# A change to a kernel

A Trainium2 kernel in raw Bass. Each change is traced through the code before it is run; then its result is given, and at the end why.

## The inputs

From the reference program:

~~~python
kernel_name = 'mk_prb_d2_jaxref_r4_91a37f'
~~~

The reference program's inputs, by name, type and shape:

~~~text
L0_attn_x: float32 [1, 4096, 256]
L0_attn_Wq: float32 [1024, 256]
L0_attn_Wk: float32 [1024, 256]
L0_attn_Wv: float32 [1024, 256]
L0_attn_Wo: float32 [256, 1024]
L0_attn_Wg: float32 [16, 256]
L0_attn_Wb: float32 [16, 256]
L0_attn_cq_w: float32 [1024, 1, 4]
L0_attn_cq_b: float32 [1024]
L0_attn_ck_w: float32 [1024, 1, 4]
L0_attn_ck_b: float32 [1024]
L0_attn_cv_w: float32 [1024, 1, 4]
L0_attn_cv_b: float32 [1024]
L0_ffn_router_w: float32 [16, 256]
L0_ffn_router_bias: float32 [16]
L0_ffn_up_proj: float32 [16, 256, 128]
L0_ffn_gate_proj: float32 [16, 256, 128]
L0_ffn_down_proj: float32 [16, 128, 256]
L0_ffn_sh_gate: float32 [256, 256]
L0_ffn_sh_up: float32 [256, 256]
L0_ffn_sh_down: float32 [256, 256]
L1_attn_Wq: float32 [256, 256]
L1_attn_bq: float32 [256]
L1_attn_Wk: float32 [256, 256]
L1_attn_bk: float32 [256]
L1_attn_Wv: float32 [256, 256]
L1_attn_bv: float32 [256]
L1_attn_Wo: float32 [256, 256]
L1_attn_bo: float32 [256]
L1_ffn_router_prob: float32 [4, 512, 4]
L1_ffn_norm_w: float32 [256]
L1_ffn_norm_b: float32 [256]
L1_ffn_q_w: float32 [256, 256]
L1_ffn_q_b: float32 [256]
L1_ffn_k_w: float32 [256, 256]
L1_ffn_k_b: float32 [256]
L1_ffn_v_w: float32 [256, 256]
L1_ffn_v_b: float32 [256]
L1_ffn_o_w: float32 [256, 256]
L1_ffn_o_b: float32 [256]
~~~

## The kernel

This version passes the check below. Parts that the changes do not touch are left out, as marked.

~~~python
from contextlib import ExitStack
import numpy as np
import concourse.bass as bass
from concourse import mybir
F32 = mybir.dt.float32
F16 = mybir.dt.float16
U32 = mybir.dt.uint32
ALU = mybir.AluOpType
ACT = mybir.ActivationFunctionType
AX = mybir.AxisListType
P = 128
T = 4096
D = 256
KC = D // P
NT = T // P
BLK = 512
NB = T // BLK
H0, KD = 16, 64
NPAIR = H0 * KD // P
C = 64
NCH = T // C
CPB = BLK // C
# ... lines 23 to 28 left out
HF = 8
DF = D // HF
# ... lines 31 to 35 left out
def shape_constants():
# ... lines 37 to 61 left out
    at = 0
    for name, a in parts.items():
        CONST_COLS[name] = (at, at + a.shape[1])
        at += a.shape[1]
    return np.ascontiguousarray(np.concatenate(list(parts.values()), 1).astype(np.float32))
# ... lines 67 to 71 left out
def wait_apart(eng, g, *waits):
    values = [eng.to_reg(value) for _, value in waits]
    eng.wait_ge(g.const_in, 16)
    for (sem, _), value in zip(waits, values):
        eng.wait_ge(sem, value)
def phase_norm_router(nc, g, ctx):
    def sb(name, shape, dt=F32):
        return ctx.enter_context(nc.sbuf_tensor(name, shape, dt))
    def ps(name, shape):
        return ctx.enter_context(nc.psum_tensor(name, shape, F32))
    sems = []
    def sem(name):
        sems.append(ctx.enter_context(nc.semaphore(name)))
        return sems[-1]
    G = BLK // P
# ... lines 87 to 106 left out
    both = sb("both", [P, G, NE])
# ... lines 108 to 131 left out
    def _(sp):
# ... lines 133 to 142 left out
        sp.wait_ge(cts_d, NB)
# ... lines 144 to 152 left out
    def _(dve):
# ... lines 154 to 163 left out
        def normalise(i):
            dve.wait_ge(rstd_d, i + 1)
            dve.wait_ge(xt_d, i * G)
            for r in range(G):
                v.tensor_scalar(xn[:, r, :], x_all[:, bass.ds(i * G + r, 1), :].rearrange("p a d -> p (a d)"),
                                mean_var[:, r, 0:1], rstd[:, r:r + 1], ALU.subtract, ALU.mult).then_inc(xn_d, 1)
# ... lines 170 to 173 left out
        def route(i):
# ... lines 175 to 186 left out
            v.reciprocal(share[:], total[:]).then_inc(wt_d, 1)
            dve.wait_ge(wt_d, i * 5 + 3)
            v.tensor_scalar(weight[:, :, 0], share[:], 0.5, None, ALU.mult).then_inc(wt_d, 1)
            dve.wait_ge(wt_d, i * 5 + 4)
            v.tensor_tensor(weight[:, :, 1], weight[:, :, 0], gap_e[:], ALU.mult).then_inc(wt_d, 1)
            dve.wait_ge(wt_d, i * 5 + 5)
            for r in range(G):
                v.tensor_scalar(first[:, r, :], g.c("iota"), top_f[:, r, 0:1], weight[:, r, 0:1],
                                ALU.is_equal, ALU.mult).then_inc(first_d, 1)
            dve.wait_ge(ct_d, i)
            for r in range(G):
                v.tensor_scalar(both[:, r, :], g.c("iota"), top_f[:, r, 1:2], weight[:, r, 1:2],
                                ALU.is_equal, ALU.mult).then_inc(first_d, 1)
# ... lines 200 to 203 left out
        with dve.Fori(0, NB - 1) as i:
# ... lines 205 to 208 left out
        add_bias(NB - 1)
        route(NB - 1)
        zg, zb = z_gates[:, :, 0:NPAIR], z_gates[:, :, NPAIR:]
        dve.wait_ge(z_d, NB)
        v.scalar_tensor_tensor(z_abs[:], zg, -1.0, zg, ALU.mult, ALU.max).then_inc(tail_v, 1)
# ... lines 214 to 218 left out
        v.reciprocal(g.beta[:], b_exp[:]).then_inc(tail_v, 1)
# ... lines 220 to 224 left out
    def _(pool):
        po = nc.gpsimd
        po.memset(g.minus_half[:], -0.5).then_inc(eps_d, 1)
        with pool.Fori(0, NB) as i:
# ... lines 229 to 233 left out
            po.tensor_copy(g.xn_t[:, :, bass.ds(i * BLK, BLK)].rearrange("p c (r t) -> p c r t", r=G),
                           xn_t[:].rearrange("p r c t -> p c r t")).then_inc(kept_d, 1)
    @block.scalar
    def _(act):
        a = nc.scalar
        def stage(i):
            act.wait_ge(lin_d, i)
            act.wait_ge(kept_d, i)
            for r in range(G):
                act.wait_ge(xt_d, i * G + (r + 1))
                a.activation(xn_t[:, r], p_xt[r][:, 0:D].rearrange("p (c t) -> p c t", c=KC), ACT.Copy).then_inc(stage_d, 1)
            act.wait_ge(lin_d, i + 1)
            a.activation(z_gates[:, bass.ds(i * CPB, CPB), :], p_gates[:, 0:CPB * 2 * NPAIR].rearrange("p (c n) -> p c n", c=CPB),
                         ACT.Copy).then_inc(z_d, 1)
# ... lines 248 to 250 left out
        def combine(i):
            act.wait_ge(ct_d, i + 1)
            a.activation(combine_t[:, bass.ds(i * BLK, BLK)], p_combine[0:NE, :], ACT.Copy).then_inc(cts_d, 1)
        stage(0)
        with act.Fori(0, NB - 1) as i:
# ... lines 256 to 258 left out
        exponential(NB - 1)
        combine(NB - 1)
# ... lines 261 to 266 left out
    def _(pe):
# ... lines 268 to 270 left out
        def products(i):
# ... lines 272 to 279 left out
            for r in range(G):
# ... lines 281 to 283 left out
                for q in range(P // C):
                    at = (r * (P // C) + q) * 2 * NPAIR
                    for h in range(2):
                        for c in range(KC):
                            last = te.matmul(p_gates[h * C:(h + 1) * C, at:at + 2 * NPAIR], xn_t[:, r, c, q * C:(q + 1) * C],
# ... lines 289 to 297 left out
        with pe.Fori(0, NB - 1) as i:
            products(i + 1)
            combine(i)
        combine(NB - 1)
# ... lines 302 to 307 left out
def phase_projections(nc, g, ctx):
    def sb(name, shape, dt=F32):
        return ctx.enter_context(nc.sbuf_tensor(name, shape, dt))
    def ps(name):
        return ctx.enter_context(nc.psum_tensor(name, [P, 512], F32))
    sems = []
    def sem(name):
        sems.append(ctx.enter_context(nc.semaphore(name)))
        return sems[-1]
# ... lines 317 to 322 left out
    raw = sb("raw", [P, RING, HALO + BLK])
    tails = sb("tails", [P, PROJ, HALO])
    conv = sb("conv", [P, RING, BLK])
# ... lines 326 to 328 left out
    square = sb("square", [P, 2, BLK])
    norm = sb("norm", [P, NPAIR, BLK])
# ... lines 331 to 341 left out
    def done(b, j):
        return b * PROJ + (j + 1)
    def blocks(engine, one):
        one(0)
        with engine.Fori(0, NB - 1) as i:
            one(i + 1)
    @block.sync
    def _(sp):
        sp.dma_start(conv_w[:], g.given["conv_w"][:, :, :, :]).then_inc(conv_in, 16)
        sp.dma_start(conv_b[:], g.given["conv_b"][:, :, :]).then_inc(conv_in, 16)
        def one(b):
            for n, name in enumerate("kqv"):
                if n == KEYS:
                    sp.wait_ge(key_d, b * NPAIR + NPAIR)
                else:
                    sp.wait_ge(done_d, done(b, (n + 1) * NPAIR - 1))
# ... lines 358 to 360 left out
        for n in range(3):
            sp.wait_ge(stored[n], 16 * NB)
    @block.tensor
    def _(pe):
        te = nc.tensor
        pe.wait_ge(g.proj_in, 16 * 3)
        def one(b):
            for j in range(PROJ):
                n, p = divmod(j, NPAIR)
                pe.wait_ge(raw_d, reused(b, j))
                for c in range(KC):
                    last = te.matmul(p_proj[j % RING][:], g.proj_w_sb[:, n, c, p * P:(p + 1) * P], g.xn_t[:, c, bass.ds(b * BLK, BLK)],
# ... lines 373 to 381 left out
    def _(act):
        a = nc.scalar
        act.wait_ge(scaled, 2)
        def one(b):
            for j in range(PROJ):
                n, p = divmod(j, NPAIR)
# ... lines 388 to 391 left out
                a.activation(raw[:, j % RING, HALO:], p_proj[j % RING][:], ACT.Copy).then_inc(raw_d, 1)
                if SQUARE_AT <= j < NPAIR + SQUARE_AT:
                    k = j - SQUARE_AT
                    act.wait_ge(norm_d, b * NPAIR + (k - 1) if k >= 2 else b * NPAIR)
                    act.wait_ge(done_d, done(b, k))
# ... lines 397 to 404 left out
    def _(dve):
        v = nc.vector
        dve.wait_ge(conv_in, 32)
        v.tensor_scalar(conv_w[:, QUERIES], conv_w[:, QUERIES], KD ** -0.5, None, ALU.mult).then_inc(scaled, 1)
        v.tensor_scalar(conv_b[:, QUERIES], conv_b[:, QUERIES], KD ** -0.5, None, ALU.mult).then_inc(scaled, 1)
        dve.wait_ge(scaled, 2)
        def one(b):
            for j in range(PROJ):
                n, p = divmod(j, NPAIR)
# ... lines 414 to 416 left out
                dve.wait_ge(raw_d, done(b, j))
                for tap in range(HALO):
                    if tap:
                        dve.wait_ge(conv_d, (b * PROJ + j) * (HALO - 1) + tap)
                    rows, cols = conv[:, j % RING, :], raw[:, j % RING, tap:tap + BLK]
                    w = conv_w[:, n, p, tap:tap + 1]
                    if tap < HALO - 1:
                        v.scalar_tensor_tensor(rows, cols, w, rows, ALU.mult, ALU.add).then_inc(conv_d, 1)
                    else:
                        chunks = "p (c t) -> p c t"
                        v.scalar_tensor_tensor(qkv[:, n, :, p, :], cols.rearrange(chunks, t=C), w, rows.rearrange(chunks, t=C),
                                               ALU.mult, ALU.add).then_inc(done_d, 1)
# ... lines 429 to 435 left out
    def _(pool):
        po = nc.gpsimd
        po.memset(tails[:], 0.0).then_inc(cleared, 1)
        pool.wait_ge(cleared, 1)
        def one(b):
            for j in range(PROJ):
                wait_apart(pool, g, (tail_d, b * PROJ + j), (done_d, reused(b, j)))
                po.tensor_copy(raw[:, j % RING, 0:HALO], tails[:, j, :]).then_inc(halo_d, 1)
                wait_apart(pool, g, (raw_d, done(b, j)), (halo_d, b * PROJ + (j + 1)))
                po.tensor_copy(tails[:, j, :], raw[:, j % RING, BLK:]).then_inc(tail_d, 1)
                for k in range(2 * (j - INVERT_AT), min(2 * (j - INVERT_AT) + 2, NPAIR)) if j >= INVERT_AT else ():
                    pool.wait_ge(rec_d, b + 1)
                    po.tensor_tensor(qkv[:, KEYS, :, k, :], qkv[:, KEYS, :, k, :], norm[:, k, :].rearrange("p (c t) -> p c t", t=C),
                                     ALU.mult).then_inc(key_d, 1)
        blocks(pool, one)
def phase_delta_experts(nc, g, ctx):
    def sb(name, shape, dt=F32):
        return ctx.enter_context(nc.sbuf_tensor(name, shape, dt))
    def ps(name, shape=None):
        return ctx.enter_context(nc.psum_tensor(name, shape or [P, NPAIR, C], F32))
    sems = []
    def sem(name):
        sems.append(ctx.enter_context(nc.semaphore("d_" + name)))
        return sems[-1]
    W = [P, NPAIR, C]
# ... lines 461 to 474 left out
    inv = sb("inv", W)
# ... lines 476 to 500 left out
    res_d, ress_d, w_d, u_d, udec_d, o_d, ocp_d = (sem(s) for s in ("res", "ress", "w", "u", "udec", "o", "ocp"))
# ... lines 502 to 514 left out
    class Counts:
        def __init__(self, eng, m, loads, group, q):
# ... lines 517 to 519 left out
            self.older = None if q is None else keep(m - 1)
            self.level = [keep(m * NL + n) for n in range(NL + 1)]
            self.loads = keep(loads * (16 * LOADS))
            self.pairs = None if q is None else keep(group * (STEPS // 2) + q // 2)
            self.paired = None if q is None else keep(group * (STEPS // 2) + q // 2 + 1)
# ... lines 525 to 533 left out
    def work_at(at):
        at, c = divmod(at, KC)
        if at < 2:
            return at, 0, c
        if at == 3 * UNITS - 1:
            return 2, UNITS - 1, c
        u, part = divmod(at + 1, 3)
        return part, u - (part == 2), c
    def unit_at(at, after):
        at -= after * KC
        part, u, c = work_at(at) if at >= 0 else (None, None, None)
# ... lines 545 to 552 left out
    def _(sp):
# ... lines 554 to 568 left out
        def group(i, last):
            each_step = NE // SHARES // STEPS
            for q in range(STEPS):
# ... lines 572 to 576 left out
                sp.wait_ge(o_d, i * STEPS + (q + 1))
# ... lines 578 to 582 left out
    def _(pe):
# ... lines 584 to 591 left out
        def of(buffer, r=None):
            if r is None:
                return lambda p, hs: buffer[hs, p, :]
            return lambda p, hs: buffer[hs, r, p, :]
        def experts(i, at):
            part, u, c = work_at(at)
# ... lines 598 to 614 left out
        def one(n, r, prepare, through):
# ... lines 616 to 624 left out
            def level_b(k):
                if prepare:
                    wait_apart(pe, g, (rows_d, n.now), (inv1_d, n.now), (up_d, n.level[k - 1]), (step_d, n.level[k]))
                    if k < NL:
                        for p, hs in heads():
                            last = te.matmul(p_low[hs, p, :], inv[hs, p, :], step[hs, p, :], start=False, stop=k == NL - 1, skip_group_check=True)
# ... lines 631 to 633 left out
                if prepare:
                    each(p_up, of(step), of(inv)).then_inc(upmm_d, 1)
# ... lines 636 to 657 left out
            if through:
# ... lines 659 to 662 left out
                last.then_inc(o_d, 1)
# ... lines 664 to 668 left out
            if prepare:
                wait_apart(pe, g, (att_d, n.now), (inv1_d, n.now))
                for p, hs in heads():
                    last = te.matmul(p_low[hs, p, :], inv[hs, p, :], g.c("eye_c")[hs, :], start=p == 0, stop=False, skip_group_check=True)
# ... lines 673 to 689 left out
    def _(act):
        a = nc.scalar
        act.wait_ge(cleared, 3)
        def one(n, r, prepare, through):
# ... lines 694 to 698 left out
            def after(at):
                u = unit_at(at, 0)
                if u is not None:
# ... lines 702 to 704 left out
            def copy_low(k):
                if prepare:
                    act.wait_ge(lowmm_d, n.level[k + 1])
                    a.activation(inv_low[:], p_low[:], ACT.Copy).then_inc(lowc_d, 1)
# ... lines 709 to 722 left out
            if through:
                act.wait_ge(res_d, n.last)
                a.activation(resid[:], p_a[:], ACT.Copy).then_inc(ress_d, 1)
# ... lines 726 to 728 left out
            if prepare:
# ... lines 730 to 732 left out
                a.activation(k_row[:, r], p_up[:], ACT.Copy).then_inc(rows_d, 1)
            fill(1)
            if through:
                act.wait_ge(proj_d, n.pairs)
                act.wait_ge(o_d, n.last)
                a.activation(o_t[:, s], p_a[:], ACT.Copy).then_inc(ocp_d, 1)
# ... lines 739 to 748 left out
            if through and s == 1:
                act.wait_ge(proj_d, n.paired)
                a.activation(g.attn_tok[:, bass.ds(n.group * (STEPS // 2) + n.q // 2, 1), :].rearrange("p a d -> p (a d)"),
                             p_b[:].rearrange("p n t -> p (n t)")[:, 0:D], ACT.Copy).then_inc(tok_d, 1)
            fill(1)
            if n.q == STEPS - 1:
                act.wait_ge(down_d, n.group * UNITS + UNITS)
                a.activation(g.xn_t[:, :, bass.ds(n.group * SUB, SUB)], p_out[:], ACT.Copy).then_inc(acc_d, 1)
        chunks(act, one)
    @block.vector
    def _(dve):
# ... lines 760 to 762 left out
        def one(n, r, prepare, through):
# ... lines 764 to 768 left out
            def after(at):
                u = unit_at(at, 1)
                if u is not None:
                    h = act_h[:, u % 2, :]
                    dve.wait_ge(tanh_d, n.group * UNITS + (u + 1))
                    v.scalar_tensor_tensor(h, h, 1.0, p_gu[u % 2][:, 0, :], ALU.add, ALU.mult).then_inc(silu_d, 1)
                    dve.wait_ge(silu_d, n.group * UNITS + (u + 1))
                    v.tensor_tensor(h, h, p_gu[u % 2][:, 1, :], ALU.mult).then_inc(glu_d, 1)
            if prepare:
# ... lines 778 to 785 left out
                v.scalar_tensor_tensor(k_g[:, r], k_t[:, r], -1.0, grow[:, r, :, 0:C], ALU.mult, ALU.mult).then_inc(kg_d, 1)
            fill(1)
            if prepare:
                dve.wait_ge(kk_d, n.now)
                dve.wait_ge(relb_d, n.now)
                v.tensor_tensor(upper[:], p_half[:], upper[:], ALU.mult).then_inc(upper_d, 1)
            fill(2)
            if prepare:
                if through:
                    dve.wait_ge(o_d, n.older)
                dve.wait_ge(rel_d, n.now)
                dve.wait_ge(qk_d, n.now)
                v.tensor_tensor(qk[:, r], p_low[:], rel[:, r, :, 1:], ALU.mult).then_inc(att_d, 1)
            fill(1)
            if through:
                dve.wait_ge(udec_d, n.older)
                dve.wait_ge(w_d, n.last)
                v.tensor_tensor(u[:], p_b[:], per_pair(g.beta, n.m - 1), ALU.mult).then_inc(u_d, 1)
# ... lines 804 to 812 left out
            for k in range(1, NL + 1):
                if prepare:
                    dve.wait_ge(half_d, n.level[k])
                    v.tensor_tensor(step[:], p_half[:], over_pairs(masks[:, k - 1, :]), ALU.mult).then_inc(step_d, 1)
                fill(2)
                if prepare:
# ... lines 819 to 825 left out
                    v.tensor_tensor(inv[:] if k < NL else inv_fin[:, r], inv[:], p_up[:], ALU.add).then_inc(up_d, 1)
# ... lines 827 to 830 left out
    def _(pool):
        po = nc.gpsimd
# ... lines 833 to 836 left out
        def one(n, r, prepare, through):
# ... lines 838 to 842 left out
            def after(at):
                i = n.group
                u = unit_at(at, 1)
                if u is not None:
# ... lines 847 to 851 left out
                    po.tensor_tensor(hidden[:, u % 2, :], act_h[:, u % 2, :], share[:, u // SHARES % 2, u % SHARES, :] if u < NE else half[:],
                                     ALU.mult).then_inc(hid_d, 1)
            if through:
                pool.wait_ge(state_d, n.last)
                po.tensor_tensor(state_dec[:], state[:], spread(grow[:, s, :, C:C + 1], W), ALU.mult).then_inc(sdec_d, 1)
            if prepare:
                pool.wait_ge(half_d, n.level[0])
                pool.wait_ge(rel_d, n.now)
                po.tensor_tensor(upper[:], rel[:, r, :, 0:C], per_pair(g.beta, n.m), ALU.mult).then_inc(relb_d, 1)
            fill(1)
            if prepare:
                pool.wait_ge(up_d, n.level[0])
                pool.wait_ge(upper_d, n.now)
                po.tensor_tensor(inv[:], upper[:], over_pairs(g.c("couples")), ALU.mult).then_inc(off_d, 1)
                pool.wait_ge(off_d, n.now)
                po.tensor_tensor(inv[:], over_pairs(g.c("eye_c")), inv[:], ALU.subtract).then_inc(inv1_d, 1)
            fill(2)
            fill(2)
            if through:
                pool.wait_ge(u_d, n.last)
                po.tensor_tensor(u_dec[:], u[:], spread(rel[:, s, :, C:C + 1], W), ALU.mult).then_inc(udec_d, 1)
            fill(1)
            if prepare:
                pool.wait_ge(grow_d, n.now)
                pool.wait_ge(qk_d, n.now)
                po.tensor_tensor(q_t[:, r], q_t[:, r], grow[:, r, :, 1:], ALU.mult).then_inc(qg_d, 1)
            fill(PLACES - 6)
        chunks(pool, one)
def phase_second_norm(nc, g, ctx):
    def sb(name, shape, dt=F32):
        return ctx.enter_context(nc.sbuf_tensor(name, shape, dt))
    def ps(name):
        return ctx.enter_context(nc.psum_tensor(name, [P, 512], F32))
    sems = []
    def sem(name):
        sems.append(ctx.enter_context(nc.semaphore("s_" + name)))
        return sems[-1]
# ... lines 889 to 921 left out
    zeros = sb("zeros", [P, BLK], F16)
# ... lines 923 to 928 left out
        sem(n) for n in ("moe", "tok", "half", "x1", "st1", "mv1", "ve1", "rs1", "xn1", "st2", "mv2", "ve2", "rs2", "z"))
    xnt_d, xns_d, zt_d, zs_d, kv_d, q_d, qk_d, v_d = (sem(n) for n in ("xnt", "xns", "zt", "zs", "kv", "q", "qk", "v"))
    kpre_d, vone_d, kmin_d, kexp_d, kf_d, sum_d, acc_d, qmin_d, qmax_d, qexp_d, qf_d = (
        sem(n) for n in ("kpre", "vone", "kmin", "kexp", "kf", "sum", "acc", "qmin", "qmax", "qexp", "qf"))
# ... lines 933 to 954 left out
    def _(sp):
# ... lines 956 to 964 left out
        def one(a, b):
            if a is not None:
                sp.wait_ge(half_d, a.free)
                sp.dma_start(x_in[:, a.r, :], g.given["x"][bass.ds(a.t * P, P), :]).then_inc(x_d[a.r], 16)
            if b is not None:
# ... lines 970 to 983 left out
    def _(pool):
        po = nc.gpsimd
# ... lines 986 to 988 left out
        def one(a, b):
# ... lines 990 to 995 left out
            if a is not None:
# ... lines 997 to 1003 left out
            if b is not None:
# ... lines 1005 to 1013 left out
    def _(pe):
        te = nc.tensor
        pe.wait_ge(w_in, 16 * LOADS)
        def one(a, b):
            if a is not None:
# ... lines 1019 to 1023 left out
            if b is None:
# ... lines 1025 to 1064 left out
    def _(act):
        a_ = nc.scalar
        act.wait_ge(ready, READY)
        def one(a, b):
            if b is None:
# ... lines 1070 to 1073 left out
            a_.activation(xn1_t[:, r], p_xn[:, 0:D].rearrange("p (c t) -> p c t", c=KC), ACT.Copy).then_inc(xns_d, 1)
# ... lines 1075 to 1090 left out
            a_.activation(qk_parts[:, r, 0], qk_f[:, r], ACT.Copy).then_inc(hi_d, 1)
            act.wait_ge(rest_d, t + 1)
            a_.activation(qk_parts[:, r, 1], qk_rest[:, r], ACT.Copy).then_inc(lo_d, 1)
        steps(act, one)
    @block.vector
    def _(dve):
# ... lines 1097 to 1100 left out
        for n in range(2):
            for c in range(KC):
                for e in range(EX):
                    v.tensor_scalar(norm_t[:, n, c, e * TILES:(e + 1) * TILES], spread(keep[:, c, e:e + 1], [P, TILES]),
                                    norm_wb[:, c, n:n + 1], None, ALU.mult).then_inc(ready, 1)
        v.tensor_scalar(qk_b[:], qk_b[:], QK_SCALE, None, ALU.mult).then_inc(ready, 1)
        v.memset(g.kv_sum[:], 0.0).then_inc(acc_d, 1)
        def one(a, b):
# ... lines 1109 to 1114 left out
                dve.wait_ge(half_d, t + 1)
                v.tensor_tensor(x1[:, r, :], x1[:, r, :], g.attn_tok[:, bass.ds(t, 1), :].rearrange("p a d -> p (a d)"), ALU.add).then_inc(x1_d, 1)
                wait_apart(dve, g, (x1_d, t + 1))
                v.bn_stats(stats[:, r, 0, :], x1[:, r, :]).then_inc(st1_d, 1)
                wait_apart(dve, g, (st1_d, t + 1))
                v.bn_aggr(mean_var[:, r, 0, :], stats[:, r, 0, :]).then_inc(mv1_d, 1)
            def normed():
                t, r = a.t, a.r
                dve.wait_ge(xnt_d, a.free)
                dve.wait_ge(rs1_d, t + 1)
                v.tensor_scalar(xn1[:, r, :], x1[:, r, :], mean_var[:, r, 0, 0:1], rstd[:, r, 0:1], ALU.subtract, ALU.mult).then_inc(xn1_d, 1)
                wait_apart(dve, g, (xn1_d, t + 1))
                v.bn_stats(stats[:, r, 1, :], xn1[:, r, :]).then_inc(st2_d, 1)
                wait_apart(dve, g, (st2_d, t + 1))
                v.bn_aggr(mean_var[:, r, 1, :], stats[:, r, 1, :]).then_inc(mv2_d, 1)
            def nested():
                t, r = a.t, a.r
                dve.wait_ge(zt_d, a.free)
                dve.wait_ge(rs2_d, t + 1)
                v.tensor_scalar(z[:, r, :], xn1[:, r, :], mean_var[:, r, 1, 0:1], rstd[:, r, 1:2], ALU.subtract, ALU.mult).then_inc(z_d, 1)
            def keys_values():
                t, r = b.t, b.r
                dve.wait_ge(sum_d, b.free)
                dve.wait_ge(kf_d, b.free)
                dve.wait_ge(kv_d, t + 1)
                v.tensor_tensor(k_pre[:, r, :], p_kv[:, 0:D], kv_b[:, 0:D], ALU.add).then_inc(kpre_d, 1)
                v.tensor_tensor(v_ones[:, r, :, 0:P], p_kv[:, D:].rearrange("p (c t) -> p c t", c=KC),
                                kv_b[:, D:].rearrange("p (c t) -> p c t", c=KC), ALU.add).then_inc(vone_d, 1)
                dve.wait_ge(kpre_d, t + 1)
                v.tensor_scalar(k_min[:, r, :], k_pre[:, r, :], 0.0, None, ALU.min).then_inc(kmin_d, 1)
            def queries():
                t, r = b.t, b.r
                dve.wait_ge(qf_d, b.free)
                dve.wait_ge(q_d, t + 1)
                for c in range(KC):
                    v.tensor_scalar(q_min[:, r, c, :], p_q[:, c * P:(c + 1) * P], q_b[:, c:c + 1], 0.0, ALU.add, ALU.min).then_inc(qmin_d, 1)
                    v.tensor_scalar(q_max[:, r, c, :], p_q[:, c * P:(c + 1) * P], q_b[:, c:c + 1], 0.0, ALU.add, ALU.max).then_inc(qmax_d, 1)
                dve.wait_ge(kexp_d, t + 1)
                v.scalar_tensor_tensor(k_feat[:, r, :], k_pre[:, r, :], 0.0, k_min[:, r, :], ALU.max, ALU.add).then_inc(kf_d, 1)
            def sums():
                t = b.t
                dve.wait_ge(v_d, t + 1)
                v.tensor_tensor(g.v_one[:, bass.ds(t, 1), :, 0:3:2, :].rearrange("p a n h d -> p (a n) h d"),
                                p_v[:, 0:D].rearrange("p (n h d) -> p n h d", h=2, d=DF), v_b[:].rearrange("p (n h d) -> p n h d", h=2, d=DF),
                                ALU.add).then_inc(vout_d, 1)
                dve.wait_ge(acc_d, t + 1)
                dve.wait_ge(sum_d, t + 1)
                v.tensor_tensor(g.kv_sum[:].rearrange("p c n -> p (c n)"), g.kv_sum[:].rearrange("p c n -> p (c n)"),
                                p_sum[:, 0:KC * (P + 1)], ALU.add).then_inc(acc_d, 1)
            if a is not None:
                residual()
            if b is not None:
                keys_values()
            if a is not None:
                normed()
            if b is not None:
                queries()
            if a is not None:
                nested()
            if b is not None:
                sums()
        steps(dve, one)
def phase_attention(nc, g, ctx):
    def sb(name, shape, dt=F32):
        return ctx.enter_context(nc.sbuf_tensor(name, shape, dt))
    sems = []
    def sem(name):
        sems.append(ctx.enter_context(nc.semaphore("a_" + name)))
        return sems[-1]
    HP = HF // 2
    NKT = T // P
    KB = T // BLK
    SUB = BLK // P
    ROW = 3 * DF
    KR = ROW + 1
    VW = 2 * DF
    NUM = (slice(0, DF), slice(3 * DF, P))
# ... lines 1192 to 1197 stand in the diff
    FINAL_AT = (20, 22, 24, 26)
    DENS_AT, DENR_AT = (1, 4), 17
    NUMS_AT = (3, 7)
    keys = sb("keys", [P, HF, T], F16)
    queries = sb("queries", [P, HP, 2, BLK], F16)
    eye_h = sb("eye_h", [P, P], F16)
    prob = sb("prob", [P, 2, 2, BLK])
    part_max = sb("part_max", [P, 2 * SUB, KB])
    row_max = sb("row_max", [P, 2 * SUB])
# ... lines 1207 to 1212 stand in the diff
    ks_block = sb("ks_block", [P, KC, P])
    den = sb("den", [P, KC, BLK])
    lin = sb("lin", [P, KC, BLK])
    lin_o = sb("lin_o", [P, KC, D])
    nest_o = sb("nest_o", [P, KC, D])
    nest_ob = sb("nest_ob", [P, KC, NB, D])
    bias = sb("bias", [P, D])
    nest_b = sb("nest_b", [P, D])
    bias_b = sb("bias_b", [P, NB, D])
    base = sb("base_block", [P, SUB, D])
    out = sb("out_tile", [P, SUB, D])
    p_s = [ctx.enter_context(nc.psum_tensor(f"p_s{n}", [P, 2, BLK], F32)) for n in range(2)]
    p_m = [ctx.enter_context(nc.psum_tensor(f"p_m{n}", [P, BLK], F32)) for n in range(2)]
    p_o = ctx.enter_context(nc.psum_tensor("p_o", [P, BLK], F32))
    p_f = ctx.enter_context(nc.psum_tensor("p_f", [P, BLK], F32))
    w_in, cleared, ready = sem("w_in"), sem("cleared"), sem("ready")
    keys_in = [sem(f"keys_in{n}") for n in range(HP)]
# ... lines 1230 to 1236 stand in the diff
    READY = 3 * NB + sum(D >> (b * EX // NB) < D for b in range(NB)) + 2 * KC
    g.used_sems = sems
    def place(h):
        return h // (HF // KC), (h % (HF // KC)) * DF
    def blocks(engine, one):
        one(0, None)
# ... lines 1243 to 1249 stand in the diff
    block = ctx.enter_context(nc.Block())
    @block.sync
    def _(sp):
        def load_queries(b, p):
            for hh in range(2):
                c, at = place(2 * p + hh)
                for n, part in enumerate((0, 0, 1)):
                    sp.dma_start(queries[n * DF:(n + 1) * DF, p, hh, :],
                                 g.parts_d[part * 2 * KC + c, at:at + DF, bass.ds(b * BLK, BLK)]).then_inc(q_in[p], 16)
        for p in range(HP):
            load_queries(0, p)
            for h in (2 * p, 2 * p + 1):
                c, at = place(h)
                for n, part in enumerate((0, 1, 0)):
                    sp.dma_start(keys[n * DF:(n + 1) * DF, h, :], g.parts_d[part * 2 * KC + KC + c, at:at + DF, 0:T]).then_inc(keys_in[p], 16)
            if p == 0:
                for dst, src in ((lin_o[:], g.given["lin_o_t"].rearrange("(c p) n -> p c n", p=P)),
                                 (nest_o[:], g.given["nest_o_t"].rearrange("(c p) n -> p c n", p=P)),
                                 (bias[:], g.given["lin_o_b"].partition_broadcast(P)), (nest_b[:], g.given["nest_o_b"].partition_broadcast(P))):
                    sp.dma_start(dst, src).then_inc(w_in, 16)
        def store(b):
            sp.wait_ge(out_d, b * SUB + SUB)
            sp.dma_start(g.out[bass.ds(b * BLK, BLK), :].rearrange("(s p) d -> p s d", p=P), out[:]).then_inc(out_out, 16)
        def one(b, before):
            sp.wait_ge(nums_d, b * KC)
            sp.dma_start(lin_q[:], g.lin_q_d[:, :, bass.ds(b * BLK, BLK)].rearrange("c p t -> p c t")).then_inc(lq_in, 16)
            for p in range(HP):
                sp.wait_ge(s_d, (b * HP + p + 1) * NKT)
                load_queries(b + 1, p)
                if p == 0:
                    if before is not None:
                        store(before)
                    sp.wait_ge(out_d, b * SUB)
                    sp.dma_start(base[:], g.base_d[bass.ds(b * BLK, BLK), :].rearrange("(s p) d -> p s d", p=P)).then_inc(base_in, 16)
        blocks(sp, one)
        store(NB - 1)
        sp.wait_ge(out_out, 16 * NB)
    @block.gpsimd
    def _(pool):
        po = nc.gpsimd
        po.tensor_copy(eye_h[:], g.c("eye")).then_inc(cleared, 1)
        po.memset(nest_ob[:], 0.0).then_inc(cleared, 1)
        pool.wait_ge(cleared, 2)
        po.memset(keys[ROW:KR, :, :], MAX_ROW).then_inc(cleared, 1)
        pool.wait_ge(w_in, 64)
        pool.wait_ge(cleared, 3)
        keep = g.c("keep").rearrange("p (c e) -> p c e", c=KC)
        for b in range(NB):
            e = b * EX // NB
            m = D >> e
            for c in range(KC):
                po.tensor_scalar(nest_ob[:, c, b, 0:m], nest_o[:, c, 0:m], keep[:, c, e:e + 1], None, ALU.mult).then_inc(ready, 1)
            po.tensor_tensor(bias_b[:, b, 0:m], bias[:, 0:m], nest_b[:, 0:m], ALU.add).then_inc(ready, 1)
            if m < D:
                po.tensor_copy(bias_b[:, b, m:], bias[:, m:]).then_inc(ready, 1)
        for c in range(KC):
            po.tensor_tensor(kv_block[:, c, :], g.kv_sum[:, c, 0:P], g.c("head_block"), ALU.mult).then_inc(ready, 1)
            po.tensor_scalar(ks_block[:, c, :], g.c("head_block"), g.kv_sum[:, c, P:], None, ALU.mult).then_inc(ready, 1)
        pool.wait_ge(ready, READY)
        def normalise(n, p):
# ... lines 1310 to 1317 stand in the diff
                    if before is not None:
                        normalise(before * HP + (HP - 1), HP - 1)
                    pool.wait_ge(attn_d, b * HF)
                    pool.wait_ge(base_in, b * 16 + 16)
                    po.tensor_tensor(base[:], base[:], spread(bias_b[:, bass.ds(b, 1), :], [P, SUB, D]), ALU.add).then_inc(bb_d, 1)
                    pool.wait_ge(bb_d, b + 1)
                    pool.wait_ge(fin_d, b * SUB)
                else:
                    normalise(b * HP + (p - 1), p - 1)
        blocks(pool, one)
        normalise(NB * HP - 1, HP - 1)
    @block.tensor
    def _(pe):
        te = nc.tensor
        def max_product(n, p, k):
            hh, sub, kb = max_step(k)
            pe.wait_ge(red_d, n * NMAX + (k - 1) if k >= 2 else n * NMAX)
            te.matmul(p_m[k % 2][:], queries[0:ROW, p, hh, sub * P:(sub + 1) * P], keys[0:ROW, 2 * p + hh, kb * BLK:(kb + 1) * BLK],
                      start=True, stop=True).then_inc(mm_d, 1)
        def max_rows(n):
            wait_apart(pe, g, (neg_d, n + 1))
            for hh in range(2):
                for sub in range(SUB):
                    last = te.matmul(p_m[hh][ROW:KR, sub * P:(sub + 1) * P], neg_max[:, hh * SUB + sub:hh * SUB + sub + 1], eye_h[:],
                                     start=True, stop=True)
            last.then_inc(row_d, 1)
        def values(n, p, j, hh):
# ... lines 1345 to 1350 stand in the diff
            if hh == 1:
                product.then_inc(pv_d, 1)
        def final(b, s):
            if s == 0:
                pe.wait_ge(lin_d, b * KC + KC)
                pe.wait_ge(attn_d, b * HF + HF)
            pe.wait_ge(out_d, b * SUB + s)
            for c in range(KC):
                te.matmul(p_f[:, 0:D], lin[:, c, s * P:(s + 1) * P], lin_o[:, c, :], start=c == 0, stop=False)
            for c in range(KC):
                last = te.matmul(p_f[:, 0:D], attn[:, c, s * P:(s + 1) * P], nest_ob[:, c, bass.ds(b, 1), :].rearrange("p a d -> p (a d)"),
                                 start=False, stop=c == KC - 1)
            last.then_inc(fin_d, 1)
        pe.wait_ge(q_in[0], 16 * LOADS)
        pe.wait_ge(keys_in[0], 16 * LOADS)
        for k in range(NMAX):
            max_product(0, 0, k)
        pe.wait_ge(cleared, 3)
        max_rows(0)
        def one(b, before):
            for p in range(HP):
                n = b * HP + p
# ... lines 1373 to 1379 stand in the diff
                    last.then_inc(s_d, 1)
                    if j == 0:
                        pe.wait_ge(keys_in[nxt], 16 * LOADS)
# ... lines 1383 to 1391 stand in the diff
                        final(before, FINAL_AT.index(j))
                    if p == 1 and j in DENS_AT:
                        c = DENS_AT.index(j)
                        if c == 0:
                            pe.wait_ge(ready, READY)
                            pe.wait_ge(lq_in, b * 16 + 16)
                            pe.wait_ge(out_d, b * SUB)
                        else:
                            pe.wait_ge(dene_d, b * KC + c)
                        te.matmul(p_f[:], ks_block[:, c, :], lin_q[:, c, :], start=True, stop=True).then_inc(dens_d, 1)
                    if p == 3 and j in NUMS_AT:
                        c = NUMS_AT.index(j)
                        pe.wait_ge(dene_d, b * KC + KC)
                        pe.wait_ge(lin_d, b * KC + c)
# ... lines 1406 to 1414 stand in the diff
    def _(act):
        a = nc.scalar
        def copy_rows(n, p):
            act.wait_ge(row_d, n + 1)
# ... lines 1419 to 1434 stand in the diff
        def max_reduce(n, k):
            hh, sub, kb = max_step(k)
            dve.wait_ge(mm_d, n * NMAX + (k + 1))
            v.tensor_reduce(part_max[:, hh * SUB + sub, kb:kb + 1], p_m[k % 2][:], AX.X, ALU.max).then_inc(red_d, 1)
        def max_end(n):
            dve.wait_ge(row_d, n)
            dve.wait_ge(red_d, n * NMAX + NMAX)
            v.tensor_reduce(row_max[:], part_max[:], AX.X, ALU.max).then_inc(max_d, 1)
            dve.wait_ge(max_d, n + 1)
            v.tensor_scalar(neg_max[:], row_max[:], -1.0 / MAX_ROW, None, ALU.mult).then_inc(neg_d, 1)
        def take(n):
            dve.wait_ge(attn_d, n * 2)
# ... lines 1447 to 1455 stand in the diff
                dve.wait_ge(out_out, b * 16)
            dve.wait_ge(fin_d, b * SUB + (s + 1))
            v.tensor_tensor(out[:, s, :], p_f[:, 0:D], base[:, s, :], ALU.add).then_inc(out_d, 1)
        for k in range(NMAX):
            max_reduce(0, k)
        max_end(0)
        def one(b, before):
            for p in range(HP):
                n = b * HP + p
                if p > 0:
                    done = b * HP + (p - 1)
                elif before is not None:
# ... lines 1468 to 1479 stand in the diff
                    if p == 0 and before is not None and j - 1 in FINAL_AT:
                        add_base(before, FINAL_AT.index(j - 1))
                    if p == 1 and j - 1 in DENS_AT:
                        c = DENS_AT.index(j - 1)
                        if c == 0:
                            dve.wait_ge(lin_d, b * KC)
                        dve.wait_ge(dens_d, b * KC + (c + 1))
                        v.tensor_scalar(den[:, c, :], p_f[:], 1e-6, None, ALU.add).then_inc(dene_d, 1)
                    if p in (1, 2) and DENR_AT <= j < DENR_AT + PIECES:
                        c, i = p - 1, j - DENR_AT
                        dve.wait_ge(dene_d, b * KC + (c + 1))
                        piece = den[:, c, i * PW:(i + 1) * PW]
                        v.reciprocal(piece, piece).then_inc(denr_d, 1)
                    if p == 3 and j - 1 in NUMS_AT:
                        c = NUMS_AT.index(j - 1)
                        if c == 0:
                            dve.wait_ge(fin_d, b * SUB)
                            dve.wait_ge(denr_d, (b + 1) * (KC * PIECES))
                        dve.wait_ge(nums_d, b * KC + (c + 1))
                        v.tensor_tensor(lin[:, c, :], p_f[:], den[:, c, :], ALU.mult).then_inc(lin_d, 1)
# ... lines 1500 to 1506 stand in the diff
def clear_semaphores(nc, g):
    runs = []
    for num in sorted(sem.num for sem in g.used_sems):
        if runs and num == runs[-1][1]:
            runs[-1][1] = num + 1
        else:
            runs.append([num, num + 1])
    for start, end in runs:
        nc.gpsimd.sem_clear(range(start, end))
def build(nc, shapes):
    g = Shared()
    g.given = {name: nc.dram_tensor(name, shape, F32, kind="ExternalInput").ap() for name, shape in shapes.items()}
    g.const_d = g.given["constants"]
    g.out = nc.dram_tensor("out", (T, D), F32, kind="ExternalOutput").ap()
    g.chunks_d = {n: nc.dram_tensor(f"{n}_d", (NCH, P, NPAIR * C), F32, kind="Internal").ap() for n in "kqv"}
    g.sums_d = nc.dram_tensor("sums_d", (NCH, 2, NPAIR * C), F32, kind="Internal").ap()
    g.combine_d = nc.dram_tensor("combine_d", (NE, T), F32, kind="Internal").ap()
    g.parts_d = nc.dram_tensor("parts_d", (2 * 2 * KC, P, T + BLK), F16, kind="Internal").ap()
    g.lin_q_d = nc.dram_tensor("lin_q_d", (KC, P, T), F32, kind="Internal").ap()
    g.base_d = nc.dram_tensor("base_d", (T, D), F32, kind="Internal").ap()
    with ExitStack() as whole:
        def sb(name, shape, dt=F32):
            return whole.enter_context(nc.sbuf_tensor(name, shape, dt))
        until_norm = whole.enter_context(ExitStack())
        g.xn_t = until_norm.enter_context(nc.sbuf_tensor("xn_t_all", [P, KC, T], F32, side="right"))
        g.const = sb("const", list(CONSTANTS.shape))
        g.c = lambda name: g.const[:, CONST_COLS[name][0]:CONST_COLS[name][1]]
        g.minus_half = sb("minus_half", [P, 1])
        g.beta = sb("beta", [P, NCH, NPAIR])
        g.cum = sb("cum", [P, NCH, NPAIR])
        g.proj_in = whole.enter_context(nc.semaphore("proj_in"))
        g.experts_in = whole.enter_context(nc.semaphore("experts_in"))
        g.const_in = whole.enter_context(nc.semaphore("const_in"))
        rows = "(c p) n -> p c n"
        with ExitStack() as until_sum:
            def sb3(name, shape):
                return until_sum.enter_context(nc.sbuf_tensor(name, shape, F32))
            g.gate_w_sb = sb3("gate_w_sb", [P, KC, NE, HID])
            g.up_w_sb = sb3("up_w_sb", [P, KC, NE, HID])
            g.down_w_sb = sb3("down_w_sb", [HID, NE, D])
            g.sh_gate_sb = sb3("sh_gate_sb", [P, KC, 2 * HID])
            g.sh_up_sb = sb3("sh_up_sb", [P, KC, 2 * HID])
            g.sh_down_sb = sb3("sh_down_sb", [P, 2, D])
            g.expert_loads = [(g.down_w_sb[:], g.given["down_w"].rearrange("e p d -> p e d")),
                              (g.sh_gate_sb[:], g.given["sh_gate_t"].rearrange(rows, p=P)), (g.sh_up_sb[:], g.given["sh_up_t"].rearrange(rows, p=P)),
                              (g.sh_down_sb[:], g.given["sh_down_t"].rearrange(rows, p=P))]
            for c in range(KC):
                g.expert_loads += [(g.gate_w_sb[:, c], g.given["gate_p"][:, c * P:(c + 1) * P, :].rearrange("e p h -> p e h")),
                                   (g.up_w_sb[:, c], g.given["up_w"][:, c * P:(c + 1) * P, :].rearrange("e p h -> p e h"))]
            with nc.sbuf_tensor("proj_w_sb", [P, 3, KC, H0 * KD], F32) as g.proj_w_sb:
                g.proj_loads = [(g.proj_w_sb[:, n], g.given[w].rearrange(rows, p=P)) for n, w in enumerate(("wk_t", "wq_t", "wv_t"))]
                with ExitStack() as ctx:
                    phase_norm_router(nc, g, ctx)
                clear_semaphores(nc, g)
                with ExitStack() as ctx:
                    phase_projections(nc, g, ctx)
                clear_semaphores(nc, g)
            g.attn_tok = until_norm.enter_context(nc.sbuf_tensor("attn_tok", [P, NT, D], F32, side="right"))
            with ExitStack() as ctx:
                phase_delta_experts(nc, g, ctx)
            clear_semaphores(nc, g)
        g.v_one = sb("v_one", [P, NT, HF // 2, 3, DF])
        g.kv_sum = sb("kv_sum", [P, KC, P + 1])
        with ExitStack() as ctx:
            phase_second_norm(nc, g, ctx)
        until_norm.close()
        with ExitStack() as ctx:
            phase_attention(nc, g, ctx)
INPUTS = {}
def lay_out(inputs):
    a = {k: np.asarray(v) for k, v in inputs.items()}
    out = {"x": a["L0_attn_x"][0], "constants": CONSTANTS}
    out["router_wt"] = a["L0_ffn_router_w"].T
    out["router_bias"] = a["L0_ffn_router_bias"]
    wg = a["L0_attn_Wg"].reshape(NPAIR, 2, D)
    wb = a["L0_attn_Wb"].reshape(NPAIR, 2, D)
    out["gate_wt"] = np.concatenate([wg.transpose(2, 1, 0), wb.transpose(2, 1, 0)], 2)
# ... lines 1584 to 1612 left out
~~~

## The check

Each version is built for the chip and then run in the instruction-level simulator with its race detector on. The run must end, and the outputs must be finite and agree with the reference within bounds. A version can fail by a data race, a semaphore race, a deadlock, NaN or inf, wrong values, a read of memory that it has not written, or a refusal by the build. The simulator fills memory that was never written with NaN and refuses most reads of bytes that still belong to an earlier tile.

## Change 1, to the kernel above

~~~diff
--- before.py
+++ after.py
@@ -1192,6 +1192,7 @@
     DEN = (slice(DF, 2 * DF), slice(2 * DF, 3 * DF))
     NMAX = 2 * SUB * KB
     MAX_END = NKT - 3
+    THIRD_AT = (10, 12, 14, 26, 27, 28)
     PIECES = 8
     PW = BLK // PIECES
     MAX_ROW = 2.0 ** 15
@@ -1207,6 +1208,7 @@
     neg_max = sb("neg_max", [P, 2 * SUB], F16)
     o_raw = sb("o_raw", [P, BLK])
     o_inv = sb("o_inv", [P, BLK])
+    o_num = sb("o_num", [P, BLK])
     attn = sb("attn", [P, KC, BLK])
     lin_q = sb("lin_q", [P, KC, BLK])
     kv_block = sb("kv_block", [P, KC, P])
@@ -1230,7 +1232,7 @@
     q_in = [sem(f"q_in{n}") for n in range(HP)]
     s_d, exp_d, pv_d, mm_d, red_d, max_d, neg_d, row_d, rowc_d = (
         sem(n) for n in ("s", "exp", "pv", "mm", "red", "max", "neg", "row", "rowc"))
-    o_d, inv_d, attn_d = sem("o"), sem("inv"), sem("attn")
+    o_d, num_d, inv_d, attn_d = sem("o"), sem("num"), sem("inv"), sem("attn")
     lq_in, base_in, dens_d, dene_d, denr_d, nums_d, lin_d, fin_d, bb_d, out_d, out_out = (
         sem(n) for n in ("lq_in", "base_in", "dens", "dene", "denr", "nums", "lin", "fin", "bb", "out", "out_out"))
     LOADS = 6
@@ -1243,7 +1245,8 @@
         with engine.Fori(0, NB - 1) as i:
             one(i + 1, i)
     def max_steps(j):
-        return range(NMAX * j // MAX_END, NMAX * (j + 1) // MAX_END) if j < MAX_END else range(0)
+        start = 2 * j + sum(t < j for t in THIRD_AT)
+        return range(start, start + 2 + (j in THIRD_AT)) if j < MAX_END else range(0)
     def max_step(k):
         hh, rest = divmod(k, NMAX // 2)
         return (hh,) + divmod(rest, KB)
@@ -1310,8 +1313,9 @@
             for hh in range(2):
                 c, at = place(2 * p + hh)
                 pool.wait_ge(attn_d, n * 2 + hh)
-                pool.wait_ge(inv_d, (n * 2 + hh + 1) * PIECES)
-                po.tensor_tensor(attn[at:at + DF, c, :], o_raw[NUM[hh], :], o_inv[NUM[hh], :], ALU.mult).then_inc(attn_d, 1)
+                pool.wait_ge(num_d, n * 2 + hh + 1)
+                pool.wait_ge(inv_d, (n + 1) * PIECES)
+                po.tensor_tensor(attn[at:at + DF, c, :], o_num[DEN[hh], :], o_inv[DEN[hh], :], ALU.mult).then_inc(attn_d, 1)
         def one(b, before):
             for p in range(HP):
                 if p == 0:
@@ -1345,6 +1349,7 @@
             if hh == 0:
                 if j == 0:
                     pe.wait_ge(o_d, n)
+                    pe.wait_ge(num_d, n * 2)
                 pe.wait_ge(exp_d, n * NKT + (j + 1))
             product = te.matmul(p_o[64 * hh:64 * hh + VW, :], g.v_one[:, j, p, hh:hh + 2, :].rearrange("p a d -> p (a d)"), prob[:, j % 2, hh, :],
                                 start=j == 0, stop=j == NKT - 1)
@@ -1373,7 +1378,7 @@
                 nxt = (p + 1) % HP
                 pe.wait_ge(rowc_d, n * 2 + 2)
                 for j in range(NKT):
-                    pe.wait_ge(exp_d, n * NKT + (j - 1) if j >= 2 else n * NKT)
+                    pe.wait_ge(exp_d, n * NKT + (j - 1) if before is not None or p > 0 or j > 0 else 0)
                     for hh in range(2):
                         last = te.matmul(p_s[j % 2][:, hh, :], keys[0:KR, 2 * p + hh, j * P:(j + 1) * P], queries[0:KR, p, hh, :],
                                          start=True, stop=True)
@@ -1383,9 +1388,13 @@
                         pe.wait_ge(q_in[nxt], (b + 1) * (16 * LOADS) if p < HP - 1 else (b + 2) * (16 * LOADS))
                     for k in max_steps(j)[:2]:
                         max_product(n + 1, nxt, k)
-                    if j >= 1:
-                        for hh in range(2):
+                    for hh in range(2):
+                        if j > 0:
                             values(n, p, j - 1, hh)
+                        elif p > 0:
+                            values(b * HP + (p - 1), p - 1, NKT - 1, hh)
+                        elif before is not None:
+                            values(before * HP + (HP - 1), HP - 1, NKT - 1, hh)
                     for k in max_steps(j)[2:]:
                         max_product(n + 1, nxt, k)
                     if p == 0 and before is not None and j in FINAL_AT:
@@ -1406,9 +1415,9 @@
                         te.matmul(p_f[:], kv_block[:, c, :], lin_q[:, c, :], start=True, stop=True).then_inc(nums_d, 1)
                     if j == NKT - 2:
                         max_rows(n + 1)
-                for hh in range(2):
-                    values(n, p, NKT - 1, hh)
         blocks(pe, one)
+        for hh in range(2):
+            values(NB * HP - 1, HP - 1, NKT - 1, hh)
         for s in range(SUB):
             final(NB - 1, s)
     @block.scalar
@@ -1419,16 +1428,26 @@
             for hh in range(2):
                 a.activation(queries[ROW:KR, p, hh, :], p_m[hh][ROW:KR, :], ACT.Copy).then_inc(rowc_d, 1)
         copy_rows(0, 0)
+        def take_nums(n):
+            act.wait_ge(attn_d, n * 2)
+            act.wait_ge(pv_d, n * NKT + NKT)
+            for hh in range(2):
+                a.activation(o_num[DEN[hh], :], p_o[NUM[hh], :], ACT.Copy).then_inc(num_d, 1)
         def one(b, before):
             for p in range(HP):
                 n = b * HP + p
                 for j in range(NKT):
-                    act.wait_ge(pv_d, n * NKT + (j - 1) if j >= 2 else n * NKT)
+                    act.wait_ge(pv_d, n * NKT + (j - 1) if before is not None or p > 0 or j > 0 else 0)
                     act.wait_ge(s_d, n * NKT + (j + 1))
                     a.activation(prob[:, j % 2], p_s[j % 2][:], ACT.Exp, scale=SCORE_SCALE).then_inc(exp_d, 1)
+                    if j == 0 and p > 0:
+                        take_nums(b * HP + (p - 1))
+                    elif j == 0 and before is not None:
+                        take_nums(before * HP + (HP - 1))
                     if j == NKT - 2:
                         copy_rows(n + 1, (p + 1) % HP)
         blocks(act, one)
+        take_nums(NB * HP - 1)
     @block.vector
     def _(dve):
         v = nc.vector
@@ -1447,9 +1466,8 @@
             dve.wait_ge(pv_d, n * NKT + NKT)
             v.tensor_copy(o_raw[:], p_o[:]).then_inc(o_d, 1)
         def invert(n, i):
-            hh, i = divmod(i, PIECES)
             dve.wait_ge(o_d, n + 1)
-            v.reciprocal(o_inv[NUM[hh], i * PW:(i + 1) * PW], o_raw[DEN[hh], i * PW:(i + 1) * PW]).then_inc(inv_d, 1)
+            v.reciprocal(o_inv[:, i * PW:(i + 1) * PW], o_raw[:, i * PW:(i + 1) * PW]).then_inc(inv_d, 1)
         def add_base(b, s):
             if s == 0:
                 dve.wait_ge(bb_d, b + 1)
@@ -1468,12 +1486,12 @@
                     done = before * HP + (HP - 1)
                 else:
                     done = None
-                if done is not None:
-                    take(done)
                 for j in range(NKT):
                     for k in max_steps(j):
                         max_reduce(n + 1, k)
-                    if done is not None and 1 <= j <= 2 * PIECES:
+                    if done is not None and j == 0:
+                        take(done)
+                    if done is not None and 1 <= j <= PIECES:
                         invert(done, j - 1)
                     if j == MAX_END:
                         max_end(n + 1)
@@ -1500,7 +1518,7 @@
         blocks(dve, one)
         last = NB * HP - 1
         take(last)
-        for i in range(2 * PIECES):
+        for i in range(PIECES):
             invert(last, i)
         for s in range(SUB):
             add_base(NB - 1, s)
~~~

### Trace

1. Hunks in order.
- `THIRD_AT` is new.
- `o_num` is new: SBUF, 512 fp32, 2 KiB per partition.
- Semaphore `num_d` is new.
- `max_steps` gets a new formula.
- Pool `normalise` reads `o_num[DEN]` and `o_inv[DEN]` and waits on `num_d` and on fewer `inv_d` counts.
- `values` gains a `num_d` wait at j=0.
- The PE `exp_d` wait at j=0, 1 changes, and the last `values` pair of each n moves into j=0 of the next n, with one pair after the loop.
- ACT gains `take_nums` (`p_o` to `o_num`) and its `pv_d` wait changes.
- DVE `invert` covers all partitions in 8 pieces, and `take` moves behind the reduces of j=0.

2. Constants: NKT=32, NB=8, SUB=4, KB=8, NMAX=64, MAX_END=29, DF=32, PIECES=8. `DEN` is rows 32:64 and 64:96; `NUM` is rows 0:32 and 96:128.

3. Do the max steps still cover 0..63 once?
- j=0 gives range(0,2) and j=9 gives 18,19.
- j=10 gives 20,21,22 and j=11 starts at 20+2... corrected: 22+1=23, which follows 22.
- j=26 starts at 52+3=55 and gives 55..57; j=27 gives 58..60; j=28 gives 61..63.
- 58+6=64, with no gap. PE and DVE call the same function, and `max_end` at j=29 waits on `red_d` for n*64+64, already issued. The `[:2]`/`[2:]` split keeps k ascending.

4. Can a score matmul overwrite `p_s` before it is read? At n≥1, j=0, PE waits `exp_d` ≥ 32n-1. That count means j=30 of n-1 has been read from `p_s[0]`. At j=1 it waits 32n, so j=31 has left `p_s[1]`. For n=0, j=0 and j=1 wait 0, on unused banks. At j=2 the wait is 32n+1. All three line up.

5. Is `prob` safe under the rotation? ACT at j=0 waits `pv_d` ≥ 32n-1: the product of j=30, the last reader of `prob[0]`, is done. At j=1 it waits 32n, which is the moved product of j=31 reading `prob[1]`. That product waits `exp_d` ≥ (n-1)*32+32. When p=0 the previous call uses p=3 and `before*HP+3`, the right n and value columns. The final pair after `blocks` is n=31, giving `pv_d`=1024.

6. Accumulation in `p_o`: `values(n,·,0,0)` now sits at PE j=1, after the j=0 pair that closes n-1, with `start` still tied to the argument j. It waits `o_d` ≥ n and `num_d` ≥ 2n. One `take` and two `take_nums` increments per n give exactly those for n-1. Hence neither reader is overrun. hh=1 follows hh=0 in PE order, in other quadrants.

7. Does the j=0 order deadlock? At n=1:
- PE issues scores, max products 0 and 1 (waiting `red_d` ≥ 64, met by n=0's prologue reductions), then the two products.
- DVE reduces 0 and 1, then `take` waits `pv_d` ≥ 32. PE needs nothing further from DVE for that.
- ACT does exp 32, then `take_nums` waits `pv_d` ≥ 32; PE's closing product needs only exp 31, counted as 32.
- At j=1 PE needs `red_d`, `o_d` and `num_d`, all behind work already released.

A middle trip, n=5 (b=1, p=1): `take_nums(4)` wants `attn_d` ≥ 8, given by `normalise(3)` in Pool's p=0 arm. Pool then waits for `base_in`, which SP issues after the s_d count of n=4 and `out_d` ≥ 4. DVE reaches that in n=4 at j=27. At n=6, `take_nums(5)` wants attn 10, from `normalise(4)`, behind that same load; the load does not wait on n=6. No cycle. Last: `take_nums(31)`, DVE `take(31)`, `normalise(31)`, then PE `final(7, s)` on `attn_d` ≥ 64.

8. Reuse of `o_num`, `o_raw`, `o_inv`: `take_nums(n)` waits `attn_d` ≥ 2n, so both Pool multiplies of n-1 have read `o_num`. `take(n)` waits the same count. Those multiplies waited `inv_d` ≥ 8n, so the reciprocals have finished reading `o_raw`, and the next inversions come after `take(n)`. Pool waits 8(n+1) and 2n+hh+1, from one ordered producer each. Row meanings: hh=0 slots are value, one; hh=1 are one, value. `o_num[32:64]` holds numerator 0 beside 1/den at `o_inv[32:64]`; `o_num[64:96]` holds rows 96:128 beside its denominators. The product goes to `attn[at:at+DF]`, as required.

9. Can the wider reciprocal produce inf? `invert` now inverts numerators too. All 128 rows of `p_o` are written, so there is no NaN from unwritten memory. A numerator is a weighted sum of 4096 values with bias `v_b`; exactly zero would be an accident, and Pool never reads those rows. The printed `sums()` does not mask the values. The risk is small.

10. Operands: ACT reads PSUM fp32 at partitions 0 and 96 and writes SBUF at 32 and 64, each 32 long and aligned. Pool touches SBUF only, with both inputs on the same rows. PSUM remains 4+2+1+1=8 banks. Printed attention buffers come to about 142.5 KiB, plus 48 for `v_one`, 2 for `kv_sum`, 4 for `beta` and `cum`, near 197 KiB with constants not counted. The limit is about 208. The constants' width is in left-out lines, but a few hundred columns fit.

11. Two engines on one bank: DVE `v.tensor_copy(o_raw[:], p_o[:])` and ACT `a.activation(o_num[DEN[hh], :], p_o[NUM[hh], :]...)` both start after `pv_d` ≥ 32(n+1), with nothing between them. They share quadrants 0 and 3 of one bank. The Trainium skill's PSUM page says that ScalarE and VectorE reads of one bank and quadrant in the same cycle collide, read against read included. This is a real hazard on silicon. As a data race it is read against read, with no value changed, and an ordering detector would commonly leave such a pair alone. Whether this simulator flags it is not settled by the printed lines.

12. The p_m traffic: `rowc_d` ≥ 2n+2 still precedes the next max products, and `copy_rows` remains after exp j=30. The `p_f` users keep their counts. `DENR_AT`=17 lies after the inversions at j 1..8.

13. Weighing: counts, rotation, reuse and values all close. The one open fault is the unordered pair of reads of `p_o`, which would come up as a bank conflict at n=1, j=0 if checked. The riskiest new access otherwise is ACT's read of `p_o`, closed against PE by `pe.wait_ge(num_d, n * 2)`. The forecast is a pass, with the bank conflict as the main alternative.

Verdict before the run: it passes the check (chance of passing: 64 in 100).

### Result

The version failed with a data race.

~~~text
PsumBankConflict: PSUM bank conflict (core 0): Activation READ(p_o) and the earlier DVE READ(p_o) both use PSUM bank 6, partitions 0-31, and nothing orders them: the earlier instruction is DVE instruction #3330 and engine Activation is only synchronized with DVE instructions through #3327.
Prior Instruction I-15322 : DVE TensorCopy wait:S[a_pv]>=32 out=[dt.float32@o_raw_set:[[512, 128], [1, 512]]] in=[dt.float32@p_o_set:[[512, 128], [1, 512]]]  update:S[a_o]++1
Current Instruction I-14019 : ACT Activation wait:S[a_pv]>=32 out=[dt.float32@o_num_set+16384:[[512, 32], [1, 512]]] in=[dt.float32@p_o_set:[[512, 32], [1, 512]], 0, 1, 0] func=ActivationFunctionType.Copy  update:S[a_num]++1
~~~

## Trying a fix

Step 11 found this: after the shared wait `a_pv` >= 32, DVE's copy into `o_raw` (#3330) and ACT's copy into `o_num` both read bank 6, partitions 0-31. ACT is synchronized only through #3327. `take_nums` needs the count that `take` posts, `o_d` >= n + 1.

~~~diff
--- before.py
+++ after.py
@@ -1431,4 +1431,5 @@
         def take_nums(n):
             act.wait_ge(attn_d, n * 2)
+            act.wait_ge(o_d, n + 1)
             act.wait_ge(pv_d, n * NKT + NKT)
             for hh in range(2):
~~~

`take(n)` posts `o_d` = n + 1 when its read is complete, so both ACT reads, and the final `take_nums(31)`, follow it. `take(n)` needs `attn_d` >= 2n and `pv_d` >= 32(n + 1); neither needs `take_nums(n)`, so no cycle forms. PE still waits for both readers. No memory or count changes. The remaining risk is a fault hidden behind this one, such as an inf from the wider reciprocal, and it looks small. Chance of passing: 88 in 100.

The patched version passed the check.

The run confirms that the `o_d` wait orders the two reads of `p_o`, without a deadlock; the patched version was not run on a chip. It cures the fault. Given up is the overlap of ACT's two copies with DVE's. The try's "neither needs `take_nums(n)`" holds by the printed lines. A wait on `num_d` ≥ 2n + 2 in `take(n)` would be another place; no run tested it.

## Why change 1 failed

The Trainium skill's PSUM page decides the case: two engines on one bank and quadrant collide even when both read, with error 1004 and mostly wrong data for the readers, so overlap on a chip would do harm. Before the change DVE was the only reader of `p_o`, and PE's overwrite waited on `o_d`. The failing version was not run on a chip.

The trace in hindsight. Step 11 quoted both lines, but then assumed that "an ordering detector would commonly leave such a pair alone", although it had just cited the page that counts reads against reads as collisions. Its "with no value changed" is also false for a chip, where by the same page colliding readers mostly get wrong data. The missing `o_d` wait in `take_nums` was visible before the run. Step 13 then ranked that missing order below a pass. Step 6 checked only PE's overwrite against the two readers; the readers against each other came only in step 11.

Step 7 also has a wrong number. At n=1, `max_product(n + 1, nxt, k)` waits `red_d` ≥ 128 for k=0 and 1, met by the reductions made during trip n=0. It does not wait for 64 from the prologue. The conclusion of no deadlock there is unaffected. In step 10 the 142.5 KiB stands, but `kv_sum` is 2*129 fp32, about 1 KiB and not 2, so the total before constants is about 195.5 KiB; the conclusion that it fits is unaffected. Step 1 says that PE's `exp_d` wait changes at j=0 and j=1; at j=1 it was 32n before and is 32n still, so only j=0 changes. Step 9's worry, the wider reciprocal, is in the patched version too, and it passed there in the simulator.

To carry over. When a change adds an engine's access to PSUM, read or write, look for what orders it against each access by another engine to the same bank and quadrant, reads against reads included; two waits on the producer's one semaphore do not order the readers.
